# A change to a kernel

A Trainium2 kernel in raw Bass for eight cores. Each change is traced through the code before it is run; then its result is given, and at the end why.

## The inputs

From the reference program:

~~~python
kernel_name = 'mk_cond_resid_d2_seqx_r2_c8b920'
_drawn_inputs = setup_inputs
def setup_inputs(seed: int=0):
    np.random.seed(seed)
    _w = jnp.asarray
    def _rec_inputs():
        import jax
        import jax.numpy as jnp
        _rk = jax.random.key(seed)
        x = 7.22e-05 + 1 * jax.random.normal(jax.random.fold_in(_rk, 1), (8, 512, 1024), jnp.float32)
        _lenS = 512 - jax.random.randint(jax.random.fold_in(_rk, 7), (8,), 0, max(1, 512 // 4) + 1, jnp.int32)
        _lenS2 = 512 - jax.random.randint(jax.random.fold_in(_rk, 8), (8,), 0, max(1, 512 // 4) + 1, jnp.int32)
        cond_2048 = jax.random.bernoulli(jax.random.fold_in(_rk, 11), 0.5063, (8, 1024)).astype(jnp.float32)
        return (x, cond_2048)
    x, cond_2048 = _rec_inputs()
    def _L0_cond_setup():
        import jax, jax.numpy as jnp
        import numpy as np
        NH = 8
        NEG = -1e+30
        key = jax.random.key(seed)
        k1, k2, k3, k4 = jax.random.split(key, 4)
        B, D, T = (4, 512, 1024)
        x = jax.random.normal(k1, (B, D, T), dtype=jnp.float32)
        mask = jax.random.randint(k2, (B, T), 0, 2).astype(jnp.float32)
        lim = float(np.sqrt(6.0 / (D + D)))
        Wq = jax.random.uniform(k3, (D, D), dtype=jnp.float32, minval=-lim, maxval=lim)
        Wo = jax.random.uniform(k4, (D, D), dtype=jnp.float32, minval=-lim, maxval=lim)
        return {'x': x, 'mask': mask, 'Wq': Wq, 'Wo': Wo}
    _L0_cond_all = _L0_cond_setup()
    _L0_cond_in = {k: v for k, v in _L0_cond_all.items() if k in ('Wq', 'Wo')}
    del _L0_cond_all
    def _L1_cond_setup():
        import jax, jax.numpy as jnp
        import numpy as np
        key = jax.random.key(seed)
        k1, k2 = jax.random.split(key)
        B, T, C, K = (4, 2048, 1024, 4)
        x = jax.random.normal(k1, (B, T, C), dtype=jnp.float32)
        w = jax.random.normal(k2, (K, 1, C), dtype=jnp.float32) * 0.1
        return {'x': x, 'w': w}
    _L1_cond_all = _L1_cond_setup()
    _L1_cond_in = {k: v for k, v in _L1_cond_all.items() if k in ()}
    del _L1_cond_all
    return {'x': x, 'cond_2048': cond_2048, 'L0_cond_Wq': _L0_cond_in['Wq'], 'L0_cond_Wo': _L0_cond_in['Wo']}
def setup_inputs(seed=0):
    import zlib
    import numpy as np
    out = dict(_drawn_inputs(seed))
    spreads = {}
    factors = {}
    for name, (base, spread) in spreads.items():
        noise = np.random.default_rng([zlib.crc32(name.encode()), seed]).standard_normal(out[name].shape)
        drawn = base * np.exp(spread * noise) if base else spread * noise
        out[name] = jnp.asarray(drawn.astype(out[name].dtype))
    for name, factor in factors.items():
        out[name] = (out[name] * factor).astype(out[name].dtype)
    return out
~~~

## The kernel

This version passes the check below. Parts that the changes do not touch are left out, as marked.

~~~python
from contextlib import ExitStack
import concourse.bass as bass
from concourse import mybir
F32, F32R, F16, I32 = mybir.dt.float32, mybir.dt.float32r, mybir.dt.float16, mybir.dt.int32
ALU, ACT, AX = mybir.AluOpType, mybir.ActivationFunctionType, mybir.AxisListType
CORES, D, T, HEADS, TAPS = 8, 512, 1024, 8, 8
P = 128
DK = D // HEADS
DC = D // P
PAIRS = HEADS // 2
TT = T // P
SCALE = DK ** -0.5
NEG = -1e30
PAD = TAPS - 1
ROW = PAD + D + TAPS
BANK = 512
SHORT = 576
NT = 5
UNITS = NT * PAIRS
WIDE, HALF = NT * P, SHORT // 2
VALUE_TILES = (0, 1, 2), (3, 4)
X_PAIR, O_BANK, N_BANK, FIFTH = 4, 6, 7, BANK - P
# ... lines 23 to 41 stand in the diff
MEAN_BANK = 6
LAG = 2
DEN_STEP = 2
SHIFT_SPOT = 1, 1
FULL_CONV_STEPS = (2,) * 8
PRODUCT_BUFFERS = 3
FULL_VECTOR_SPOTS = (PAIRS + 1, 0, 1), (PAIRS + 2, 0, 0), (PAIRS + 2, 4, 1)
S0, S1, X0, X1, O, N = SLOTS = range(6)
class Memory:
    pass
class Plan:
    def __init__(self, blocks):
# ... lines 54 to 56 left out
        self.units = [(qb, p) for qb in range(len(blocks)) for p in range(PAIRS)]
        self.n_p, self.n_s = 3, 2
        nt, units = self.nt, range(len(self.units))
        self.use, self.count, self.turn = {}, [0] * len(SLOTS), 0
        for i in range(nt):
            self._add(("T", i), (S0, S1, X0, X1)[i % 4])
        for key in self.opening():
# ... lines 64 to 67 left out
        self.beside = self._beside()
# ... lines 69 to 91 left out
    def _add(self, key, slot=None):
        if key[0] in ("DEN", "RB", "MB"):
# ... lines 94 to 104 left out
    def pieces(self, u):
        heads = [(0, 1)] if u < 2 else [(0,), (1,)]
# ... lines 107 to 111 left out
    def opening(self):
        maxima, following = ([("M", u, piece) for piece in self.pieces(u)] for u in range(2))
# ... lines 114 to 119 left out
    def _beside(self):
        nt, units = self.nt, range(len(self.units))
        beside = {(u, i, late): [] for u in units for i in range(nt) for late in range(2)}
# ... lines 123 to 138 left out
    def maxima_spots(self, u):
        nt, at = self.nt, u - 2
        before = [(at - 1, nt - 1, 1)] if at > 0 else []
        return before + [(at, i, late) for i in range(nt - 2) for late in range(2)]
    def side(self, u, i):
# ... lines 144 to 172 left out
def wait(eng, sem, value):
    if value > 0:
        eng.wait_ge(sem, value)
# ... lines 176 to 204 left out
def take_indices(nc, dve, m, group, found):
    first, end = GROUPS[group]
    dve.wait_ge(m.found, group + 1)
    return nc.vector.tensor_copy(m.token_at[:, first:end], found[:, first:end])
def setup_pool(nc, pool, m):
# ... lines 210 to 215 left out
    nc.gpsimd.memset(m.ident[:], 0.0).then_inc(m.blank, 1)
# ... lines 217 to 220 left out
    nc.gpsimd.memset(m.xg[:, :, 0:PAD], 0.0).then_inc(m.shapes_ready, 1)
# ... lines 222 to 238 left out
        last = nc.tensor.matmul(m.mean_sums[:, c:c + 1], m.mean_row[:, c * P:(c + 1) * P], m.ones[:, 0:1],
                                start=True, stop=True)
# ... lines 241 to 256 left out
        last = nc.tensor.matmul(pos[:, j + 1:TT + 1], m.ones_h[:], m.mask_wide[:, j:j + 1].to_broadcast([P, TT - j]),
                                start=False, stop=True, skip_group_check=True)
# ... lines 259 to 265 left out
def setup_scalar(nc, act, m):
    act.wait_ge(m.shapes_ready, 2)
    nc.scalar.activation(m.ident_r[:], m.ident[:], ACT.Copy).then_inc(m.ident_ready, 1)
    act.wait_ge(m.wq_in, 16)
    nc.scalar.activation(m.wq_hi[:], m.wq_t[:], ACT.Copy).then_inc(m.wq_high, 1)
# ... lines 271 to 319 left out
        last = nc.gpsimd.tensor_tensor(m.wo_lo[:, c, :], m.wo_t[:, c, :], f32(m.wo_hi[:, c, :]), ALU.subtract)
# ... lines 321 to 330 left out
        def sb(name, shape, dt=F32):
            return ctx.enter_context(nc.sbuf_tensor(f"{name}_general", shape, dt))
# ... lines 333 to 338 left out
        r.recip = sb("recip", [P, TT])
# ... lines 340 to 343 left out
def tensor_program(nc, pe, m, r, plan):
# ... lines 345 to 386 left out
    def maxima(u, piece):
        p, (i, a, heads) = plan.units[u][1], piece
        s = claim(("M", u, piece))
        pe.wait_ge(m.q_high, 2 * (p + 1))
        for hh in heads:
            rows = slice(hh * DK, (hh + 1) * DK)
            high = r.q_parts[rows, p, 1, :]
            last = nc.tensor.matmul(s[:, hh, 0:half] if len(heads) > 1 else first_bank(s)[:, 0:half],
                                    high[:, i * P:(i + 1) * P], high[:, a * half:(a + 1) * half], start=True, stop=True)
        filled(last, ("M", u, piece))
# ... lines 397 to 405 left out
    def scores(u, i):
# ... lines 407 to 414 left out
        for n in range(4):
            for hh in range(2):
                rows = slice(hh * DK, (hh + 1) * DK)
# ... lines 418 to 423 left out
    def context(u, i):
        qb, p = plan.units[u]
        nq = plan.blocks[qb][1] - plan.blocks[qb][0]
        if i == 0:
            claim(("O", u))
            pe.wait_ge(m.mean_taken, 1)
            if qb == 0:
                for a in range(2):
                    pe.wait_ge(m.free[plan.slot(("V", p, a))], plan.after(("V", p, a)))
        pe.wait_ge(m.free[plan.slot(("S", u, i))], plan.after(("S", u, i)))
        for hh in range(2):
            last = nc.tensor.matmul(m.psum[O][hh * DK:(hh + 1) * DK, 0:nq],
                                    r.v[:, p, i * P + hh * DK:i * P + (hh + 1) * DK],
                                    r.prob[:, (u * nt + i) % plan.n_p, hh, 0:nq], start=i == 0, stop=i == nt - 1)
        last.then_inc(m.contexts, 1)
# ... lines 439 to 447 left out
    def spread(u):
# ... lines 449 to 459 left out
    def output_rows(j, pairs):
        if pairs[0] == 0:
            claim(("W", j))
        w = bank(("W", j))
        for c in pairs:
            for n, (ct, wo) in enumerate(((r.xt_hi, m.wo_hi), (r.xt_lo, m.wo_hi), (r.xt_hi, m.wo_lo))):
                last = nc.tensor.matmul(w, ct[:, c, j * P:(j + 1) * P], wo[:, c, :],
                                        start=c == 0 and n == 0, stop=c == PAIRS - 1 and n == 2)
        if pairs[-1] == PAIRS - 1:
            filled(last, ("W", j))
# ... lines 470 to 479 left out
    def work(key):
# ... lines 481 to 509 left out
    for key in plan.opening():
        work(key)
    behind = []
# ... lines 513 to 535 left out
def scalar_program(nc, act, m, r, plan):
# ... lines 537 to 555 left out
    def shift(u, hh):
        s = ready(("SH", u, hh))
        row, n = hh * DK, len(plan.tiles(u)) * P
# ... lines 559 to 562 left out
    def probabilities(u, i):
        qb = plan.units[u][0]
        nq = plan.blocks[qb][1] - plan.blocks[qb][0]
        s = ready(("S", u, i))
        step = u * nt + i
        if step >= plan.n_p:
            act.wait_ge(m.contexts, step - plan.n_p + 1)
            act.wait_ge(m.summed, plan.summed(*divmod(step - plan.n_p, nt)))
        drained(nc.scalar.activation(r.prob[:, step % plan.n_p, :, 0:nq], s[:, :, 0:nq], ACT.Exp,
                                     bias=m.tail[:, i:i + 1], scale=SCALE), ("S", u, i))
    def raw_context(u):
# ... lines 574 to 577 left out
        nc.scalar.activation(r.raw[:, u % 2, 0:nq], m.psum[O][:, 0:nq], ACT.Copy).then_inc(m.free[O], 1)
    def high_of_context(u):
# ... lines 580 to 582 left out
        nc.scalar.activation(r.xt_hi[:, p, q0:q1], r.raw[:, u % 2, 0:q1 - q0], ACT.Copy).then_inc(m.ctx_high, 1)
    def mean_values():
        act.wait_ge(m.mean_summed, 1)
        nc.scalar.activation(m.xbar[:], m.mean_sums, ACT.Copy, scale=1.0 / T).then_inc(m.channel_mean, 1)
        act.wait_ge(m.mean_projected, 1)
        nc.scalar.activation(m.mean_hi[:], m.mean_column, ACT.Copy).then_inc(m.mean_high, 1)
    def mean_row():
        s = ready(("MB",))
        drained(nc.scalar.activation(m.mean_row[:], s, ACT.Copy), ("MB",))
    def extra(i):
        if i == 0:
            act.wait_ge(m.wq_low, DC)
            act.wait_ge(m.wo_low, 1)
            act.wait_ge(m.full[N], plan.after(("MB",)))
            act.wait_ge(m.free[N], plan.after(("MB",)))
# ... lines 598 to 601 left out
    def work(key):
        if key[0] == "SH":
            shift(*key[1:])
        elif key[0] == "V":
            copy_values(*key[1:])
        elif key[0] == "Q":
            high_of_projection(*key[1:])
        elif key[0] == "MQ":
            mean_values()
        elif key[0] == "MB":
            mean_row()
# ... lines 613 to 619 left out
    nc.scalar.activation(m.wo_hi[:], m.wo_t[:], ACT.Copy).then_inc(m.wo_high, 1)
    for key in plan.opening():
# ... lines 622 to 635 left out
def vector_program(nc, dve, m, r, plan):
# ... lines 637 to 649 left out
    def low_of_projection(p, a):
# ... lines 651 to 653 left out
        drained(nc.vector.tensor_tensor(low, s[:, 0:half], f32(high), ALU.subtract), ("Q", p, a))
# ... lines 655 to 657 left out
    def maxima(u, piece):
        i, a, heads = piece
        first = plan.tiles(u)[0]
        s = ready(("M", u, piece))
        s = s[:, :, 0:half] if len(heads) > 1 else first_bank(s)[:, 0:half].rearrange("p (o n) -> p o n", o=1)
        drained(nc.vector.tensor_reduce(r.neg_max[:, u % 2, a, heads[0]:heads[-1] + 1, i - first], s, AX.X,
                                        ALU.max, negate=True), ("M", u, piece))
        if piece == plan.pieces(u)[-1]:
            n = len(plan.tiles(u))
            for done in plan.pieces(u)[-2:]:
                dve.wait_ge(m.free[plan.slot(("M", u, done))], plan.after(("M", u, done)))
            if u > 1:
                for hh in range(2):
                    last = ("SH", u - 2, hh)
                    dve.wait_ge(m.full[plan.slot(last)], plan.after(last))
            nc.vector.tensor_tensor(r.neg_row[:, u % 2, 0:2 * n].rearrange("p (h i) -> p h i", h=2),
                                    r.neg_max[:, u % 2, 0, :, 0:n], r.neg_max[:, u % 2, 1, :, 0:n],
                                    ALU.min).then_inc(m.maxima_taken, 1)
    def reciprocals(u):
# ... lines 677 to 680 left out
        drained(nc.vector.reciprocal(r.recip[:, 0:n], s[:, 0:n]), ("DEN", u))
    def normalise(u):
        nq = plan.width(u)
        s = ready(("RB", u))
        dve.wait_ge(m.free[O], plan.after(("O", u)))
# ... lines 686 to 693 left out
    def add_attended(j):
        x, w = m.xg[:, j, PAD:PAD + D], first_bank(ready(("W", j)))
        dve.wait_ge(m.extra_added, j + 1)
        drained(nc.vector.scalar_tensor_tensor(x, w, m.valid[:, j:j + 1], x, ALU.mult, ALU.add), ("W", j))
    def conv_step(j, what):
        n = plan.conv_index[j, what]
        x, y = m.xg[:, j, PAD:PAD + D], m.y[:, j, :]
        wait(dve, m.conv, n)
        if what == "add":
            add_attended(j)
        elif what == 0:
            dve.wait_ge(m.free[plan.slot(("W", j))], plan.after(("W", j)))
# ... lines 706 to 708 left out
        else:
            tap = what - 1
            ins = nc.vector.scalar_tensor_tensor(y, m.xg[:, j, tap:tap + D],
# ... lines 712 to 721 left out
    def work(key):
        if key[0] == "DEN":
            reciprocals(key[1])
        elif key[0] == "RB":
            normalise(key[1])
        elif key[0] == "M":
            maxima(key[1], key[2])
        elif key[0] == "Q":
            low_of_projection(*key[1:])
        elif key[0] == "MQ":
            low_of_mean()
        elif key[0] == "W" and key[3] == PAIRS:
            conv_to(plan.conv_index[key[1], "add"] + 1)
# ... lines 735 to 737 left out
    take_indices(nc, dve, m, len(GROUPS) - 1, m.banks[FOUND_BANKS[-1]]).then_inc(m.indices, 1)
# ... lines 739 to 746 left out
    for key in plan.opening():
# ... lines 748 to 759 left out
def gpsimd_program(nc, pool, m, r, plan):
# ... lines 761 to 772 left out
    pool.wait_ge(m.indices, len(GROUPS))
# ... lines 774 to 776 left out
    pool.wait_ge(m.free[N], plan.after(("MB",)))
# ... lines 778 to 781 left out
    for u, (qb, _) in enumerate(plan.units):
# ... lines 783 to 802 left out
def unit(n):
    return divmod(n, PAIRS)
def joint(n):
    return n >= (NT - 1) * PAIRS
def exps_to(n):
    return 2 * (n + 1) if not joint(n) else 2 * (NT - 1) * PAIRS + n + 1 - (NT - 1) * PAIRS
class Order:
    def __init__(self):
        self.index, self.banks, self.prior = {}, {}, {}
# ... lines 812 to 850 stand in the diff
    def _probabilities(self, n):
        if joint(n):
            return [(("PA", n), (X_PAIR + n % 2,))]
        return [(("PA", n), (X_PAIR,)), (("PV", n), (X_PAIR + 1,))]
# ... lines 855 to 860 stand in the diff
        self.prior[key] = sorted({self.holder[n] for n in regions if n in self.holder})
        self.holder.update({n: key for n in regions})
    def done(self, key):
        return exps_to(key[1]) if key[0] == "S" else self.index[key] + 1
def short_memory(nc, m):
    r = Memory()
    with ExitStack() as ctx:
        def sb(name, shape, dt=F32):
            return ctx.enter_context(nc.sbuf_tensor(f"{name}_short", shape, dt))
        r.xt_hi, r.xt_lo = sb("xt_hi", [P, DC, WIDE], F32R), sb("xt_lo", [P, DC, WIDE], F32R)
        r.q_parts = sb("q_parts", [P, PAIRS, 2, WIDE], F32R)
        r.v = sb("v", [P, PAIRS, WIDE])
        r.prob = sb("prob", [P, 2, 2, SHORT])
        r.turned = sb("turned", [P, 2, WIDE])
        r.ctx_hi, r.ctx_lo = sb("ctx_hi", [P, 2, PAIRS, P], F32R), sb("ctx_lo", [P, 2, PAIRS, P], F32R)
# ... lines 876 to 882 stand in the diff
        r.attended_mean = sb("attended_mean", [P, DC])
        r.tap_diag = [sb("tap_diag", [P, TAPS, P], F32R)]
    return r
def late_memory(nc, m, r):
    with ExitStack() as ctx:
        def sb(name, shape, dt=F32):
            return ctx.enter_context(nc.sbuf_tensor(f"{name}_late", shape, dt))
        r.rows_hi = [sb(f"rows_hi{n}", [P, PAD + D], F32R) for n in range(len(TENSOR_TILES))]
        r.rows_lo = [sb(f"rows_lo{n}", [P, PAD + D], F32R) for n in range(len(TENSOR_TILES))]
        r.tap_diag += [sb(f"tap_diag{n}", [P, TAPS, P], F32R) for n in range(1, len(TENSOR_TILES))]
def short_tensor(nc, pe, m, r, order):
    def claim(key):
        for k in order.prior[key]:
            pe.wait_ge(m.taken[k[0]], order.done(k))
        return m.banks[order.banks[key][0]]
    def taken(key):
        pe.wait_ge(m.taken[key[0]], order.done(key))
    def made(ins, key):
        ins.then_inc(m.made[key[0]], 1)
    def turn(out, rows):
        return nc.tensor.matmul(out, rows, m.ident[:], start=True, stop=True, is_transpose=True)
# ... lines 904 to 910 left out
    def project(p, a):
        q = claim(("Q", p, a))
        cols = slice(a * HALF, (a + 1) * HALF)
        if p == 0:
            pe.wait_ge(m.t_high, 3 if a == 0 else NT)
# ... lines 916 to 926 left out
    def values(p, a):
        v = claim(("V", p, a))
        taken(("Q", p, 1))
        pe.wait_ge(m.ident_ready, 1)
        pe.wait_ge(m.blanked, 1)
        for n, i in enumerate(VALUE_TILES[a]):
            for part in (1, 0):
                last = nc.tensor.matmul(v[:, n * P:(n + 1) * P], r.q_parts[:, p, part, i * P:(i + 1) * P],
                                        m.ident_r[:], start=part == 1, stop=part == 0)
# ... lines 936 to 946 stand in the diff
        for term, (own, other) in enumerate(((1, 1), (1, 0), (0, 1))):
            for a in range(2):
                keys = slice(a * HALF, (a + 1) * HALF)
                flags = {"start": term == 0, "stop": term == 2}
                if joint(n):
                    last = nc.tensor.matmul(s[:, a, 0:HALF], r.last_queries[:, p, own, :],
                                            r.q_parts[:, p, other, keys], **flags)
                else:
                    for hh in range(2):
                        rows = slice(hh * DK, (hh + 1) * DK)
                        last = nc.tensor.matmul(m.pairs[hh][:, a, 0:HALF], r.q_parts[rows, p, own, t * P:(t + 1) * P],
                                                r.q_parts[rows, p, other, keys], **flags)
        made(last, ("S", n))
    def turn_probabilities(key):
        kind, n = key
        s = claim(key)
        hh = 1 if kind == "PV" else 0
        pe.wait_ge(m.exps, exps_to(n) if joint(n) or hh else exps_to(n) - 1)
        for i in range(NT - 1):
# ... lines 966 to 984 stand in the diff
        if t == 0:
            taken(("V", p, 1))
        taken(("PA", n))
        if not joint(n):
            taken(("PV", n))
        pe.wait_ge(m.fifth_taken, n + 1)
        for i in range(NT):
            rows = slice(0, P if i < NT - 1 else DK)
            for hh in range(2):
                if joint(n):
                    probs = r.turned[rows, 0, i * P + hh * DK:i * P + (hh + 1) * DK]
                    out = s[hh * DK:(hh + 1) * DK, 0:DK]
                else:
                    probs, out = r.turned[rows, hh, i * P:(i + 1) * P], s[hh * DK:(hh + 1) * DK, 0:P]
                last = nc.tensor.matmul(out, r.v[rows, p, i * P + hh * DK:i * P + (hh + 1) * DK], probs,
                                        start=i == 0, stop=i == NT - 1)
        made(last, ("O", n))
# ... lines 1002 to 1012 stand in the diff
        if pairs[-1] == PAIRS - 1:
            made(last, ("W", j))
    def convolve_part(j, part):
        turn = TENSOR_TILES.index(j)
        if part:
            pe.wait_ge(m.rows_low, turn + 1)
            rows = r.rows_lo[turn]
        else:
            claim(("C", j))
            pe.wait_ge(m.taps_spread, (turn + 1) * TAPS)
            pe.wait_ge(m.rows_high, turn + 1)
            rows = r.rows_hi[turn]
        y = m.banks[order.banks["C", j][0]]
        for tap in range(TAPS):
            last = nc.tensor.matmul(y, r.tap_diag[turn][:, tap, :], rows[:, tap:tap + D],
                                    start=part == 0 and tap == 0, stop=part == 1 and tap == TAPS - 1)
        if part:
            made(last, ("C", j))
# ... lines 1031 to 1043 left out
    def work(key):
# ... lines 1045 to 1052 left out
        elif key[0] in ("PA", "PV"):
            turn_probabilities(key)
        elif key[0] == "R":
            spread(key[1])
        elif key[0] == "O":
            context(key[1])
        elif key[0] == "MEAN":
            mean_values()
# ... lines 1061 to 1069 stand in the diff
    for key in order.opening:
        work(key)
# ... lines 1072 to 1084 stand in the diff
    output_rows(NT - 1, [3])
    convolve_part(NT - 1, 0)
    convolve_part(NT - 1, 1)
def short_scalar(nc, act, m, r, order):
    next_product = [0]
    def made(key):
        act.wait_ge(m.made[key[0]], order.done(key))
        return m.banks[order.banks[key][0]]
    def taken(ins, key):
        ins.then_inc(m.taken[key[0]], 1)
    def high_of_rows(i):
        s = made(("T", i))
        nc.scalar.activation(r.xt_hi[:, :, i * P:(i + 1) * P], s.rearrange("p (c n) -> p c n", c=DC),
                             ACT.Copy).then_inc(m.t_high, 1)
    def high_of_projection(p, a):
        s = made(("Q", p, a))
        nc.scalar.activation(r.q_parts[:, p, 1, a * HALF:(a + 1) * HALF], s[:, 0:HALF],
                             ACT.Copy).then_inc(m.q_high, 1)
    def copy_values(p, a):
        s, tiles = made(("V", p, a)), VALUE_TILES[a]
        taken(nc.scalar.activation(r.v[:, p, tiles[0] * P:(tiles[-1] + 1) * P], s[:, 0:len(tiles) * P], ACT.Copy),
              ("V", p, a))
    def probabilities(n):
        for hh in range(1 if joint(n) else 2):
            act.wait_ge(m.maxima_taken, exps_to(n) if joint(n) else exps_to(n) - 1 + hh)
            s = m.pairs[order.pair(n) + hh]
            nc.scalar.activation(r.prob[:, n % 2, hh, :].rearrange("p (a k) -> p a k", a=2), s[:, :, 0:HALF], ACT.Exp,
                                 bias=r.neg_max[:, n % 2, hh:hh + 1], scale=-1.0,
                                 accum_out=r.sums[:, n % 2, hh:hh + 1]).then_inc(m.exps, 1)
            if n and hh == 0:
                copy_fifth(n - 1)
    def copy_turned(key):
        taken(nc.scalar.activation(r.turned[:, 0, 0:(NT - 1) * P], made(key), ACT.Copy), key)
    def copy_fifth(n):
        heads = slice(0, 1 if joint(n) else 2)
        nc.scalar.activation(r.turned[0:DK, heads, (NT - 1) * P:NT * P], m.pairs[order.pair(n + 1)][0:DK, heads, FIFTH:BANK],
                             ACT.Copy).then_inc(m.fifth_taken, 1)
    def high_of_context(n):
        t, p = unit(n)
        nq = DK if joint(n) else P
        if t > 1 and p == 0:
            act.wait_ge(m.made["W"], order.done(("W", t - 2)))
        act.wait_ge(m.normalised, n + 1)
        nc.scalar.activation(r.ctx_hi[:, t % 2, p, 0:nq], m.banks[O_BANK][:, 0:nq], ACT.Copy).then_inc(m.ctx_high, 1)
    def channel_means(half):
# ... lines 1130 to 1133 left out
    def high_of_wo(c):
        act.wait_ge(m.wo_in, 16)
        nc.scalar.activation(m.wo_hi[:, c, :], m.wo_t[:, c, :], ACT.Copy).then_inc(m.wo_high, 1)
# ... lines 1137 to 1139 left out
    def spread_tap(turn, tap):
        j = TENSOR_TILES[turn]
        act.wait_ge(m.taps_ready, 1)
        factor = m.xg[:, j, PAD + D + tap:PAD + D + tap + 1] if tap < PAD else m.last_tap[:, j:j + 1]
        nc.scalar.activation(r.tap_diag[turn][:, tap, :], m.ident[:], ACT.Copy,
                             scale=factor).then_inc(m.taps_spread, 1)
    def high_of_attended(j):
        act.wait_ge(m.taken["W"], order.done(("W", j)))
        nc.scalar.activation(r.rows_hi[TENSOR_TILES.index(j)][:], m.xg[:, j, 0:PAD + D],
                             ACT.Copy).then_inc(m.rows_high, 1)
    def product(n):
        j, tap = MADE[n]
        if n == 0:
            act.wait_ge(m.taps_ready, 1)
            act.wait_ge(m.taken["MB"], 1)
        if n >= PRODUCTS:
            act.wait_ge(m.extra_added, EXTRAS.index(MADE[n - PRODUCTS]) + 1)
        rows, factor = ((m.mean_row[:], m.invalid[:, j:j + 1]) if tap is None else
                        (m.xg[:, j, tap:tap + D], m.xg[:, j, PAD + D + tap:PAD + D + tap + 1]))
        nc.scalar.activation(r.product[:, n % PRODUCTS, :], rows, ACT.Copy, scale=factor).then_inc(m.extra_made, 1)
    def last_product(j):
        act.wait_ge(m.extra_added, EXTRAS.index((j, None)) + 1)
# ... lines 1162 to 1169 left out
    def copy_convolved(j):
        s = made(("C", j))
        taken(nc.scalar.activation(m.y[:, j, :], s, ACT.Copy), ("C", j))
    def work(key):
        if key[0] == "Q":
            high_of_projection(*key[1:])
        elif key[0] == "V":
            copy_values(*key[1:])
        elif key[0] == "MB":
            mean_row()
        elif key[0] == "PA":
            copy_turned(key)
    for i in range(NT):
        high_of_rows(i)
# ... lines 1184 to 1213 stand in the diff
def short_vector(nc, dve, m, r, order):
    next_step = [0]
    def made(key):
        dve.wait_ge(m.made[key[0]], order.done(key))
        return m.banks[order.banks[key][0]]
    def taken(ins, key):
        ins.then_inc(m.taken[key[0]], 1)
# ... lines 1221 to 1226 left out
    def low_of_projection(p, a):
        s = made(("Q", p, a))
        dve.wait_ge(m.q_high, order.done(("Q", p, a)))
        low, high = (r.q_parts[:, p, n, a * HALF:(a + 1) * HALF] for n in range(2))
        taken(nc.vector.tensor_tensor(low, s[:, 0:HALF], f32(high), ALU.subtract), ("Q", p, a))
    def last_queries(p):
        dve.wait_ge(m.taken["Q"], order.done(("Q", p, 1)))
        dve.wait_ge(m.blanked, 2)
        for hh in range(2):
            rows = slice(hh * DK, (hh + 1) * DK)
            nc.vector.tensor_copy(r.last_queries[rows, p, :, hh * DK:(hh + 1) * DK],
                                  f32(r.q_parts[rows, p, :, (NT - 1) * P:SHORT])).then_inc(m.last_ready, 1)
    def mean_through_wo(chunks):
# ... lines 1240 to 1244 left out
                                                  r.attended_mean[:, c:c + 1])
        if chunks[-1] == DC - 1:
            taken(last, ("MEAN",))
    def maxima(n, hh):
        dve.wait_ge(m.made["S"], n + 1)
        s = m.pairs[order.pair(n) + hh][:, :, 0:HALF]
        nc.vector.tensor_tensor_reduce(s, s, r.mask_row[:].rearrange("p (a k) -> p a k", a=2), -SCALE, BIG, ALU.add,
                                       ALU.min, r.neg_max[:, n % 2, hh:hh + 1]).then_inc(m.maxima_taken, 1)
    def copy_turned(n):
        taken(nc.vector.tensor_copy(r.turned[:, 1, 0:(NT - 1) * P], made(("PV", n))), ("PV", n))
    def invert(n):
# ... lines 1256 to 1265 stand in the diff
        dve.wait_ge(m.taken["R"], order.done(("R", n)))
        o = made(("O", n))
        if joint(n):
            for hh in range(2):
                rows, cols = (slice(hh * DK, (hh + 1) * DK),) * 2
                last = nc.vector.tensor_tensor(o[rows, 0:DK], o[rows, 0:DK], r.spread[rows, cols], ALU.mult)
# ... lines 1272 to 1280 left out
    def add_attended(j):
        x, w = m.xg[:, j, PAD:PAD + D], made(("W", j))
        dve.wait_ge(m.extra_added, EXTRAS.index((j, None)) + 1)
        taken(nc.vector.scalar_tensor_tensor(x, w, m.valid[:, j:j + 1], x, ALU.mult, ALU.add), ("W", j))
    def low_of_attended(j):
        turn = TENSOR_TILES.index(j)
        dve.wait_ge(m.taken["W"], order.done(("W", j)))
        dve.wait_ge(m.rows_high, turn + 1)
        nc.vector.tensor_tensor(r.rows_lo[turn][:], m.xg[:, j, 0:PAD + D], f32(r.rows_hi[turn][:]),
                                ALU.subtract).then_inc(m.rows_low, 1)
    def conv_step(j, tap):
        x, y = m.xg[:, j, PAD:PAD + D], m.y[:, j, :]
        if tap == PAD:
            if j < NT:
                dve.wait_ge(m.taken["W"], order.done(("W", j)))
            else:
                dve.wait_ge(m.extra_added, EXTRAS.index((j, None)) + 1)
            dve.wait_ge(m.taken["MB"], 1)
            dve.wait_ge(m.wo_low, DC)
            ins = nc.vector.tensor_scalar(y, x, m.last_tap[:, j:j + 1], None, ALU.mult)
        else:
            dve.wait_ge(m.conv, CONV_STEPS.index((j, tap - 1 if tap else PAD)) + 1)
            ins = nc.vector.scalar_tensor_tensor(y, m.xg[:, j, tap:tap + D],
# ... lines 1304 to 1306 left out
    def conv_to(count):
        for step in CONV_STEPS[next_step[0]:count]:
            conv_step(*step)
        next_step[0] = max(next_step[0], count)
    def work(key):
        if key[0] == "Q":
# ... lines 1313 to 1325 stand in the diff
                            ALU.mult).then_inc(m.chain, 1)
    for i in range(NT):
        low_of_rows(i)
    for key in order.opening:
# ... lines 1330 to 1344 stand in the diff
            last_queries(n - PAIRS)
        if n == TAPS_AT:
            for j in range(TT):
                dve.wait_ge(m.rows_in[j], 16)
            dve.wait_ge(m.shapes_ready, 3)
# ... lines 1350 to 1360 stand in the diff
    normalise(UNITS - 1)
    low_of_context(UNITS - 1)
    add_attended(NT - 1)
    low_of_attended(NT - 1)
    conv_to(len(CONV_STEPS))
def short_gpsimd(nc, pool, m, r, order):
# ... lines 1367 to 1369 left out
    def store(j):
        if j in TENSOR_TILES:
            pool.wait_ge(m.taken["C"], order.done(("C", j)))
        elif j in POOL_TILES:
            pool.wait_ge(m.extra_added, EXTRAS.index((j, PAD - 1)) + 1)
        else:
# ... lines 1376 to 1382 stand in the diff
        j, tap = EXTRAS[n]
        x, y = m.xg[:, j, PAD:PAD + D], m.y[:, j, :]
        if n == 0:
            pool.wait_ge(m.taken["MB"], 1)
        if tap == 0:
            pool.wait_ge(m.last_products, POOL_TILES.index(j) + 1)
        if tap:
            pool.wait_ge(m.extra_added, n)
        if (j, tap) in MADE:
            made = MADE.index((j, tap))
            pool.wait_ge(m.extra_made, made + 1)
            more = r.product[:, made % PRODUCTS, :]
        else:
            more = m.mean_row[:]
        to = x if tap is None else y
        ins = nc.gpsimd.tensor_tensor(to, to, more, ALU.add)
# ... lines 1399 to 1405 stand in the diff
    for j in STORES:
        store(j)
    pool.wait_ge(m.stored, 16 * TT)
def cond_attn_conv(nc, x_rows, x, maskT, wqT, woT, wo, out):
    with ExitStack() as ctx:
        def sb(name, shape, dt=F32):
            return ctx.enter_context(nc.sbuf_tensor(name, shape, dt))
        def sem(name):
            return ctx.enter_context(nc.semaphore(name))
        def sems(name, n):
            return [sem(f"{name}{i}") for i in range(n)]
# ... lines 1417 to 1424 left out
        m.ident, m.ident_r = sb("ident", [P, P]), sb("ident_r", [P, P], F32R)
# ... lines 1426 to 1439 left out
        m.pairs = [s[:] for s in two]
        m.banks = [s[:, a, :] for s in two for a in range(2)] + [s[:, :] for s in one]
        m.psum = m.pairs[0:2] + m.banks[X_PAIR:]
        m.mean_column, m.mean_sums = (m.banks[MEAN_BANK][:, n * DC:(n + 1) * DC] for n in range(2))
        m.iotas, m.blank, m.shapes_ready = sem("iotas"), sem("blank"), sem("shapes_ready")
        m.mask_in, m.mask_ready, m.wq_in = sem("mask_in"), sem("mask_ready"), sem("wq_in")
        m.wo_in, m.counted, m.mirrored = sem("wo_in"), sem("counted"), sem("mirrored")
        m.placed, m.count_ready, m.rows_summed = sem("placed"), sem("count_ready"), sem("rows_summed")
        m.mean_summed = sem("mean_summed")
        m.tokens_ready, m.chosen, m.found = sem("tokens_ready"), sem("chosen"), sem("found")
        m.indices, m.chain, m.ident_ready = sem("indices"), sem("chain"), sem("ident_ready")
        m.wq_high, m.wq_low, m.wo_high = sem("wq_high"), sem("wq_low"), sem("wo_high")
        m.wo_low, m.channel_mean, m.ranges_ready = sem("wo_low"), sem("channel_mean"), sem("ranges_ready")
        m.diag_ready, m.t_high, m.q_high = sem("diag_ready"), sem("t_high"), sem("q_high")
        m.ctx_high, m.ctx_low, m.maxima_taken = sem("ctx_high"), sem("ctx_low"), sem("maxima_taken")
        m.contexts, m.summed, m.conv = sem("contexts"), sem("summed"), sem("conv")
        m.stored, m.zeroed, m.taps_ready = sem("stored"), sem("zeroed"), sem("taps_ready")
        m.mean_projected, m.mean_taken = sem("mean_projected"), sem("mean_taken")
        m.mean_high = sem("mean_high")
        m.extra_made, m.extra_added, m.last_products = sem("extra_made"), sem("extra_added"), sem("last_products")
        m.normalised = sem("normalised")
        m.taps_spread, m.rows_high, m.blanked = sem("taps_spread"), sem("rows_high"), sem("blanked")
# ... lines 1462 to 1468 stand in the diff
        m.rows_in = sems("rows_in", TT)
        m.full, m.free = sems("full", len(SLOTS)), sems("free", len(SLOTS))
        with ExitStack() as early:
            def early_sb(name, shape, dt=F32):
                return early.enter_context(nc.sbuf_tensor(name, shape, dt))
            m.choice = early_sb("choice", [P, TT, T], F16)
            m.order_i, m.order_h = early_sb("order_i", [P, T], I32), early_sb("order_h", [P, T], F16)
            m.before = early_sb("before", [P, P], F16)
# ... lines 1477 to 1489 left out
        def _(pe):
# ... lines 1491 to 1493 left out
        def _(act):
# ... lines 1495 to 1497 left out
        def _(dve):
# ... lines 1499 to 1501 left out
        def _(pool):
# ... lines 1503 to 1505 left out
        def _(sp):
# ... lines 1507 to 1522 left out
~~~

## The check

Each version is built for the chip and then run in the instruction-level simulator with its race detector on. The run must end, and the outputs must be finite and agree with the reference within bounds. A version can fail by a data race, a semaphore race, a deadlock, NaN or inf, wrong values, a read of memory that it has not written, or a refusal by the build. The simulator fills memory that was never written with NaN and refuses most reads of bytes that still belong to an earlier tile. The race detector takes semaphore waits and drains, with what follows from them, as order. Queue order serves between TensorE's matmuls and transposes, except in the row-tile case below; on another engine it does not order a compute instruction's write after an earlier compute instruction's read, whatever the distance. It also counts as data races, when nothing orders them, two engines on one PSUM bank and 32-partition quadrant, reads included; two matmuls from different row tiles of one tiling mode into one bank and quadrant; and two Pool instructions in which different Q7 cores both read or both write the same 16 partitions, the cores being counted from each operand's start partition. A wait on an engine's compute instruction covers its earlier compute instructions. Most reads of SBUF or PSUM bytes last written under another tensor's name are refused, padding included.

## Change 1, to the kernel above

~~~diff
--- before.py
+++ after.py
@@ -23,19 +23,17 @@
 KINDS = "T", "Q", "V", "S", "PA", "PV", "X", "R", "O", "W", "C", "F", "MEAN", "MB"
 BIG = 3e38
 CHAIN = 3
-TENSOR_TILES, POOL_TILES = (0, 2, 4), (7,)
-ATTENDED_AT = {0: 7, 2: 14}
-SPREAD_AT = 5, 10, 14
-MEANS_AT, WO_AT, TAPS_AT = (2, 3), (3, 4), 5
+TENSOR_TILES, POOL_TILES = (4,), (7, 0)
+SPREAD_AT, MEANS_AT, WO_AT, TAPS_AT = 9, (1, 2), (3, 4), 5
 TAP_ORDER = (PAD,) + tuple(range(PAD))
-CONV_STEPS = [(j, tap) for tap in TAP_ORDER for j in (5, 6)] + [(j, tap) for j in (1, 3) for tap in TAP_ORDER]
-CONV_BY = 7 * (0,) + (2, 4, 6, 8, 10, 12, 14, 17, 20, 23, 24, 26, 29)
-EXTRAS = [(0, None), (5, None), (6, None), (1, None), (7, None), (2, None)] + [(7, tap) for tap in range(PAD)] + \
-    [(3, None), (4, None)]
+CONV_STEPS = [(j, tap) for tap in TAP_ORDER for j in (5, 6)] + [(j, tap) for j in (1, 2, 3) for tap in TAP_ORDER]
+CONV_BY = 6 * (0,) + (2, 5, 8, 11, 14, 16, 18, 20, 22, 24, 26, 28, 30, 32)
+EXTRAS = [(j, None) for j in (0, 5, 6, 1, 7)] + [(7, tap) for tap in range(PAD)] + [(2, None), (3, None), (4, None)] + \
+    [(0, tap) for tap in range(PAD)]
 MADE = [(j, tap) for j, tap in EXTRAS if j < NT or tap is not None]
 PRODUCTS = 3
-MADE_BY = 5 * (0,) + (2, 3, 4, 5, 6, 7, 8, 9, 10, 11, 12) + 4 * (12,)
-STORES = 0, 7, 5, 6, 2, 1, 4, 3
+MADE_BY = 5 * (0,) + (2, 4, 5, 6, 8, 9, 11, 12, 14, 15, 17, 18, 19, 19, 19)
+STORES = 7, 5, 6, 0, 1, 2, 3, 4
 GROUPS = (0, 1), (1, 3), (3, 5), (5, TT)
 FOUND_BANKS = 3, 1, 3, 1
 WARM = 2, 2, 3, 2
@@ -812,39 +810,34 @@
         self.counts, self.holder = {}, {}
         self.opening = [(("T", 0), (0,)), (("T", 1), (2,)), (("T", 2), (4,)), (("T", 3), (5,)), (("T", 4), (O_BANK,)),
                         (("Q", 0, 0), (N_BANK,)), (("Q", 0, 1), (4,)), (("Q", 1, 0), (5,))]
-        between = {1: [(("Q", 2, 0), (N_BANK,))], 2: [(("Q", 3, 0), (N_BANK,))], 3: [(("V", 3, 0), (N_BANK,))]}
         beside = {0: [(("Q", 1, 1), (O_BANK,)), (("V", 0, 0), (N_BANK,)), (("V", 0, 1), (4,))],
-                  1: [(("Q", 2, 1), (4,))],
-                  2: [(("Q", 3, 1), (4,))],
-                  3: [(("V", 3, 1), (4,))],
-                  4: [(("MEAN",), (N_BANK,))],
-                  5: [(("MB",), (N_BANK,))],
-                  6: [(("W", 0), (N_BANK,))],
-                  8: [(("C", 0), (N_BANK,))],
-                  10: [(("W", 1), (N_BANK,))],
-                  13: [(("W", 2), (N_BANK,))],
-                  15: [(("C", 2), (N_BANK,))],
-                  17: [(("W", 3), (N_BANK,))]}
-        behind = {1: [(("V", 1, 0), (N_BANK,)), (("V", 1, 1), (5,))],
-                  2: [(("V", 2, 0), (N_BANK,)), (("V", 2, 1), (5,))],
-                  3: [(("F",), (N_BANK,))]}
+                  1: [(("Q", 2, 0), (N_BANK,)), (("Q", 2, 1), (O_BANK,)), (("V", 1, 0), (N_BANK,)),
+                      (("V", 1, 1), (4,))],
+                  2: [(("Q", 3, 0), (N_BANK,)), (("Q", 3, 1), (4,)), (("V", 2, 0), (N_BANK,)), (("V", 2, 1), (5,))],
+                  3: [(("V", 3, 0), (N_BANK,)), (("V", 3, 1), (4,)), (("F",), (5,)), (("MEAN",), (N_BANK,))],
+                  4: [(("MB",), (N_BANK,))],
+                  5: [(("W", 0, 0), (N_BANK,)), (("W", 0, 1), None)],
+                  6: [(("W", 0, 2), None), (("W", 0, 3), None)]}
+        for n in range(PAIRS + 3, UNITS):
+            t, p = divmod(n - 3, PAIRS)
+            beside[n] = [(("W", t, p), (N_BANK,) if p == 0 else None)]
         self.units, self.side = [], []
         for key, regions in self.opening:
             self._add(key, regions)
         for n in range(UNITS):
             row = [(("S", n), (0, 1, 2, 3) if not joint(n) else (2 * (n % 2), 2 * (n % 2) + 1))]
+            if n > 1:
+                row += [(("O", n - 2), (O_BANK,))]
             if n:
-                row += self._probabilities(n - 1)[:1] + between.get(n, []) + self._probabilities(n - 1)[1:]
-                row += [(("R", n - 1), (O_BANK,))] + beside.get(n, []) + [(("O", n - 1), (O_BANK,))]
-            else:
-                row += beside.get(n, [])
-            row += behind.get(n, [])
+                row += self._probabilities(n - 1)
+            row += beside[n]
+            if n:
+                row += [(("R", n - 1), (O_BANK,))]
             for key, regions in row:
                 self._add(key, regions)
             self.units.append([key for key, _ in row])
-            self.side.append([key for key, _ in between.get(n, []) + beside.get(n, []) + behind.get(n, [])])
         n = UNITS - 1
-        for key, regions in [(("W", NT - 1), (N_BANK,))] + self._probabilities(n) + \
+        for key, regions in [(("O", n - 1), (O_BANK,))] + self._probabilities(n) + \
                 [(("R", n), (O_BANK,)), (("O", n), (O_BANK,)), (("C", NT - 1), (0,))]:
             self._add(key, regions)
         self.opening = [key for key, _ in self.opening]
@@ -855,6 +848,9 @@
     def pair(self, n):
         return n % 2 if joint(n) else 0
     def _add(self, key, regions):
+        key = key[:2] if key[0] == "W" else key
+        if regions is None:
+            return
         self.index[key] = self.counts.get(key[0], 0)
         self.counts[key[0]] = self.index[key] + 1
         self.banks[key] = regions
@@ -876,7 +872,7 @@
         r.last_queries = sb("last_queries", [P, PAIRS, 2, P], F32R)
         r.mask_row = sb("mask_row", [P, SHORT])
         r.neg_max, r.sums, r.recip = sb("neg_max", [P, 2, 2]), sb("sums", [P, 2, 2]), sb("recip", [P, 2, 2])
-        r.shares, r.spread = sb("shares", [P, 2, P]), sb("spread", [P, P])
+        r.spread = sb("spread", [P, P])
         r.product = m.x_by_channel[:, 0:2, :].rearrange("p c t -> p (c t)")[:, 0:PRODUCTS * D].rearrange(
             "p (n d) -> p n d", d=D)
         r.xbar = sb("xbar", [P, DC])
@@ -936,11 +932,10 @@
         made(last, ("V", p, a))
     def scores(n):
         t, p = unit(n)
+        if n:
+            turn_fifth(n - 1)
         taken(("Q", p, 1))
         claim(("S", n))
-        if n:
-            wait(pe, m.fifth_taken, n - 2)
-            turn_fifth(n - 1)
         if joint(n):
             pe.wait_ge(m.last_ready, 2 * (p + 1))
         s = m.pairs[order.pair(n)]
@@ -966,19 +961,22 @@
             last = turn(s[:, i * P:(i + 1) * P], r.prob[:, n % 2, hh, i * P:(i + 1) * P])
         made(last, key)
     def turn_fifth(n):
-        pe.wait_ge(m.exps, exps_to(n))
+        wait(pe, m.fifth_taken, n if not joint(n + 1) else n - 1)
         for hh in range(1 if joint(n) else 2):
+            pe.wait_ge(m.exps, exps_to(n) if joint(n) else exps_to(n) - 1 + hh)
             last = turn(m.pairs[order.pair(n + 1)][0:DK, hh, FIFTH:BANK], r.prob[:, n % 2, hh, (NT - 1) * P:SHORT])
         return last
     def spread(n):
         s = claim(("R", n))
+        pe.wait_ge(m.inverted, n + 1)
         if joint(n):
-            pe.wait_ge(m.inverted, n + 1)
-            rows = r.recip[:, n % 2, 0:1].to_broadcast([P, P])
+            last = turn(s[:, P:2 * P], r.recip[:, n % 2, 0:1].to_broadcast([P, P]))
         else:
-            pe.wait_ge(m.widened, n + 1)
-            rows = r.shares[:, n % 2, :]
-        made(turn(s[:, P:2 * P], rows), ("R", n))
+            for hh in range(2):
+                last = nc.tensor.matmul(s[hh * DK:(hh + 1) * DK, P:2 * P],
+                                        r.recip[:, n % 2, hh:hh + 1].to_broadcast([P, DK]), m.ident[:],
+                                        start=True, stop=True)
+        made(last, ("R", n))
     def context(n):
         t, p = unit(n)
         s = claim(("O", n))
@@ -1002,11 +1000,11 @@
     def output_rows(j, pairs):
         if pairs[0] == 0:
             claim(("W", j))
-            pe.wait_ge(m.wo_high, DC)
-            pe.wait_ge(m.wo_low, DC)
         w = m.banks[order.banks["W", j][0]]
         for p in pairs:
             pe.wait_ge(m.ctx_low, j * PAIRS + p + 1)
+            pe.wait_ge(m.wo_high, p + 1)
+            pe.wait_ge(m.wo_low, p + 1)
             for n, (ct, wo) in enumerate(((r.ctx_hi, m.wo_hi), (r.ctx_lo, m.wo_hi), (r.ctx_hi, m.wo_lo))):
                 last = nc.tensor.matmul(w, ct[:, j % 2, p, :], wo[:, p, :],
                                         start=p == 0 and n == 0, stop=p == PAIRS - 1 and n == 2)
@@ -1061,9 +1059,7 @@
         elif key[0] == "MB":
             mean_row()
         elif key[0] == "W":
-            output_rows(key[1], range(PAIRS))
-        elif key[0] == "C":
-            convolve_part(key[1], 0)
+            output_rows(key[1], [key[2]])
         elif key[0] == "F":
             search(nc, pe, m, len(GROUPS) - 1, claim(key))
     idle_products(nc, m, WARM[-1])
@@ -1072,13 +1068,11 @@
     for n in range(UNITS):
         for key in order.units[n]:
             work(key)
-        if ("C", 0) in order.units[n] or ("C", 2) in order.units[n]:
-            convolve_part(order.side[n][0][1], 1)
     last = UNITS - 1
-    output_rows(NT - 1, range(2))
+    turn_fifth(last).then_inc(m.made["X"], 1)
+    context(last - 1)
     turn_probabilities(("PA", last))
-    pe.wait_ge(m.fifth_taken, last - 1)
-    turn_fifth(last).then_inc(m.made["X"], 1)
+    output_rows(NT - 1, [1])
     output_rows(NT - 1, [2])
     spread(last)
     context(last)
@@ -1184,30 +1178,23 @@
     for key in order.opening:
         work(key)
     for n in range(UNITS):
+        probabilities(n)
         if n > 1:
             high_of_context(n - 2)
-        probabilities(n)
         for key in order.units[n]:
             work(key)
-        for j, at in ATTENDED_AT.items():
-            if n == at:
-                high_of_attended(j)
-            if n == at + 3:
-                copy_convolved(j)
         if n in MEANS_AT:
             channel_means(MEANS_AT.index(n))
         if n in WO_AT:
             for c in range(2):
-                high_of_wo(DC - 1 - 2 * WO_AT.index(n) - c)
+                high_of_wo(2 * WO_AT.index(n) + c)
         products_to(MADE_BY[n])
-        for turn, at in enumerate(SPREAD_AT):
-            if at <= n < at + 4:
-                for tap in range(2 * (n - at), 2 * (n - at) + 2):
-                    spread_tap(turn, tap)
+        if SPREAD_AT <= n < SPREAD_AT + TAPS:
+            spread_tap(0, n - SPREAD_AT)
     high_of_context(UNITS - 2)
-    copy_turned(("PA", UNITS - 1))
     act.wait_ge(m.made["X"], 1)
     copy_fifth(UNITS - 1)
+    copy_turned(("PA", UNITS - 1))
     high_of_context(UNITS - 1)
     high_of_attended(NT - 1)
     copy_convolved(NT - 1)
@@ -1256,10 +1243,6 @@
         heads = slice(0, 1 if joint(n) else 2)
         dve.wait_ge(m.exps, exps_to(n))
         nc.vector.reciprocal(r.recip[:, n % 2, heads], r.sums[:, n % 2, heads]).then_inc(m.inverted, 1)
-        if not joint(n):
-            dve.wait_ge(m.inverted, n + 1)
-            nc.vector.tensor_copy(r.shares[:, n % 2, :].rearrange("p (h k) -> p h k", h=2),
-                                  r.recip[:, n % 2, :].unsqueeze(2).to_broadcast([P, 2, DK])).then_inc(m.widened, 1)
     def copy_spread(n):
         taken(nc.vector.tensor_copy(r.spread[:], made(("R", n))[:, P:2 * P]), ("R", n))
     def normalise(n):
@@ -1313,13 +1296,11 @@
             low_of_projection(*key[1:])
         elif key[0] == "PV":
             copy_turned(key[1])
-        elif key[0] == "R":
-            copy_spread(key[1])
         elif key[0] == "F":
-            taken(take_indices(nc, dve, m, len(GROUPS) - 1, m.banks[N_BANK]), key)
+            taken(take_indices(nc, dve, m, len(GROUPS) - 1, m.banks[order.banks[key][0]]), key)
         elif key[0] == "MEAN":
             mean_through_wo(range(DC))
-        elif key[0] == "W":
+        elif key[0] == "W" and key[2] == PAIRS - 1:
             add_attended(key[1])
     low_of_wq(nc, dve, m)
     nc.vector.tensor_scalar(r.mask_row[:], m.order_h[:, 0:SHORT], m.rank[:, TT:TT + 1], NEG, ALU.is_ge,
@@ -1330,15 +1311,16 @@
         work(key)
     dve.wait_ge(m.chain, CHAIN + 1)
     for n in range(UNITS):
+        maxima(n, 0)
+        if not joint(n):
+            maxima(n, 1)
         if n > 1:
             normalise(n - 2)
-        maxima(n, 0)
+        for key in order.units[n]:
+            if key[0] != "R":
+                work(key)
         if n > 1:
             low_of_context(n - 2)
-        if not joint(n):
-            maxima(n, 1)
-        for key in order.units[n]:
-            work(key)
         if n == 1:
             choose(nc, dve, m, len(GROUPS) - 1)
         if PAIRS <= n < 2 * PAIRS:
@@ -1350,11 +1332,10 @@
             nc.vector.tensor_scalar(m.last_tap[:], m.xg[:, :, ROW - 1], 1.0, None,
                                     ALU.add).then_inc(m.taps_ready, 1)
             dve.wait_ge(m.taps_ready, 1)
-        for j, at in ATTENDED_AT.items():
-            if n == at:
-                low_of_attended(j)
         conv_to(CONV_BY[n])
         invert(n)
+        if n:
+            copy_spread(n - 1)
     normalise(UNITS - 2)
     low_of_context(UNITS - 2)
     copy_spread(UNITS - 1)
@@ -1376,7 +1357,7 @@
             pool.wait_ge(m.conv, CONV_STEPS.index((j, PAD - 1)) + 1)
         scatter(j)
     def low_of_wo_chunk(c):
-        pool.wait_ge(m.wo_high, DC - c)
+        pool.wait_ge(m.wo_high, c + 1)
         nc.gpsimd.tensor_tensor(m.wo_lo[:, c, :], m.wo_t[:, c, :], f32(m.wo_hi[:, c, :]),
                                 ALU.subtract).then_inc(m.wo_low, 1)
     def extra(n):
@@ -1399,7 +1380,7 @@
         ins.then_inc(m.extra_added, 1)
     pool.wait_ge(m.taken["F"], 1)
     gather(nc, pool, m, len(GROUPS) - 1)
-    for c in reversed(range(DC)):
+    for c in range(DC):
         low_of_wo_chunk(c)
     for n in range(len(EXTRAS)):
         extra(n)
@@ -1462,7 +1443,7 @@
         m.made = {kind: sem(f"made_{kind}") for kind in KINDS}
         m.taken = {kind: sem(f"taken_{kind}") for kind in KINDS if kind not in ("S", "O")}
         m.exps, m.inverted, m.last_ready = sem("exps"), sem("inverted"), sem("last_ready")
-        m.widened, m.fifth_taken = sem("widened"), sem("fifth_taken")
+        m.fifth_taken = sem("fifth_taken")
         m.taken["S"], m.taken["O"] = m.exps, m.ctx_low
         m.rows_low, m.wo_rows_in = sem("rows_low"), sem("wo_rows_in")
         m.x_in = sems("x_in", 2)
~~~

### Trace

1. Hunks, in order.
 - Constants: `TENSOR_TILES` becomes (4,) and `POOL_TILES` (7, 0). `CONV_STEPS`, `EXTRAS`, `MADE_BY` and `STORES` are redrawn.
 - `Order`: a row becomes S(n), O(n-2), PA/PV(n-1), side work, R(n-1). The W key is split into four pairs, and `_add` drops entries whose regions are None.
 - `short_memory`: `r.shares` is removed.
 - PE: `turn_fifth(n-1)` moves before the claim of S(n), with new waits. `spread` uses two matmuls, `output_rows` waits per chunk, and the tail is reordered.
 - Scalar: `probabilities(n)` moves before `high_of_context(n-2)`. The tiles 0 and 2 convolution work goes.
 - Vector: both maxima come first, then `normalise(n-2)`, and `copy_spread(n-1)` comes last. `widened` goes.
 - Pool: the `wo` chunks ascend.

2. Counts. `MADE` holds (0,None), (1,None), seven of tile 7, three of tiles 2 to 4, and seven of tile 0, which makes 19. `MADE_BY` has 5+15 = 20 entries and ends at 19. `CONV_STEPS` has 16+24 = 40 and `CONV_BY` has 6+14 = 20 entries, with the rest finished by the last `conv_to`. For n = 7..19, `divmod(n - 3, PAIRS)` gives W(1,0) to W(4,0), and the tail adds pairs 1, 2 and 3 of tile 4. The counts agree.

3. Are the W keys found? `key[:2]` is indexed only for the entry that has a bank, while the rows keep triples. `output_rows(key[1], [key[2]])` and `key[2] == PAIRS - 1` use them properly. W(0,3) at row 6 waits `ctx_low` 4, given by vector trip 5, so no cycle arises there.

4. Can product (0,0) read `xg[:, 0]` before `add_attended(0)` writes it? Product 12 is made at scalar n = 13, behind `maxima_taken` waits for unit 13. Vector issued `add_attended(0)` at n = 6, and a wait on its later maxima covers it. Ordered. The body that places `last_product` is left out, so its exact place is not judged.

5. The Pool chain: (2,None) is extra 12 and product 9, made by scalar n = 11, and `add_attended(2)` comes at vector n = 14. (7,0) waits `last_products` 1 and (0,0) waits 2. `product(n)` waits on the extra three products earlier. No cycle shows in the printed lines.

6. Bank O: O(n-2) claims after R(n-2), which `copy_spread(n-2)` released at the end of vector trip n-1. R(n-1) claims after O(n-2), hence `ctx_low` n-1. Is that circular? Vector needs for its trip only keys that PE issues before R(n-1), and scalar gives `high_of_context(n-2)` after `probabilities(n)`, which needs only S(n). No cycle. `r.spread` is single, but `copy_spread(n-1)` needs R(n-1), made after PE saw `low_of_context(n-2)`, itself issued after `normalise(n-2)`. That write after read is ordered.

7. `spread` for two heads writes partitions 0–63 and 64–127, columns 128–255 of bank 6, from SBUF `r.recip` and `m.ident`, both fp32. PE may read SBUF and write PSUM, and the column halves start on quadrants. It waits `inverted` n+1, so removing `widened` loses nothing there.

8. Does `turn_fifth` write banks 0 and 1 under a reader? For hh = 0 it waits `exps_to(n) - 1`, so head 0 has left pair 0, and head 1 lives in banks 2 and 3. For n = 5 it waits `fifth_taken` 5, which covers `copy_fifth(4)`. At the boundary, `turn_fifth(15)` waits only 14, because `joint(16)` holds, although it writes pair 0, which `copy_fifth(14)` reads. Is that open? PE already issued R(14) in row 15, whose claim waits `ctx_low` 14. The low part must follow the high part of context 13, which scalar issues after `probabilities(15)` and hence after `copy_fifth(14)`. The wait inside `low_of_context` is left out, but the subtraction needs `ctx_hi`. Later, `turn_fifth(17)` waits 16 and `turn_fifth(19)` waits 18, each covering the previous copy from pair 0. Closed.

9. Next, the SBUF destination of those copies. `r.turned = sb("turned", [P, 2, WIDE])` has one slot per head and none per unit. `copy_fifth(n)` writes `r.turned[0:DK, heads, (NT - 1) * P:NT * P]`, that is partitions 0–63, columns 512–639. `context(n)` reads the same bytes at i = 4, with `rows = slice(0, ... DK)`. The read after write is kept by `pe.wait_ge(m.fifth_taken, n + 1)`. Which line keeps the next copy behind the read?

10. In the old rows O(n-1) closed row n, so S(n+1) and the exps behind it came after the reader on PE. Now row 2 on PE is S(2), O(0), PA(1), PV(1). On scalar, trip 2 begins `probabilities(2)`: wait `maxima_taken` 5, exp of head 0, then `copy_fifth(1)`. Vector's `maxima(2, 0)` waits only `m.made["S"]` ≥ 3, signalled by S(2)'s last matmul, which stands before O(0). So `copy_fifth(1)` is ordered after S(2) but not after `context(0)`, which still has to read fifth tile 0 from the same columns.

11. Could another wait close it? Before `copy_fifth(1)` scalar has passed only trips 0 and 1: exps, Q and V copies, and `copy_turned(("PA", 0))`. None follows O(0). `high_of_context(0)`, which waits `normalised` 1 and would imply O(0), is now issued after `probabilities(2)`. On PE, `context(0)` waits `fifth_taken` ≥ 1, which does not hold off the second copy. The `copy_turned` writes to columns 0–511 are safe, since PA(1) and PV(1) are issued after O(0) and the Trainium skill's TensorE page says matmuls complete in program order. Only the fifth tile is exposed.

12. A middle trip, n = 10: PE issues S(10), O(8), while scalar runs exp 21 and then `copy_fifth(9)` over the tile that O(8) reads. The same holds at n = 19: `copy_fifth(18)` against `context(17)`, head slot 0. In the tail, `context(18)` is issued after `turn_fifth(19)` signals `made["X"]`, on which scalar then does `copy_fifth(19)`: unordered again.

13. The engines run independently and synchronise only through semaphores, as the Trainium skill's architecture page states, so PE's read and ScalarE's write of these SBUF bytes have no order from n = 2 on. The detector needs no bad timing to see this, and no build refusal, deadlock or unwritten read was found ahead of it. The forecast is a data race on `r.turned`, columns 512–639, between `context(n-2)` and `copy_fifth(n-1)`.

Verdict before the run: it fails with a data race (chance of passing: 5 in 100).

### Result

The version failed with a data race.

~~~text
RaceCondition: Single-core race (core 0)
WRITE(turned_short) without proper synchronization with prior op READ(turned_short) which is PE instruction #220, but this WRITE is only synchronized with PE instructions through #211.
Prior Instruction I-362 :  PE Matmult out=[dt.float32@bank6_set:[[512, 64], [1, 128]]] in=[dt.float32@turned_short_set+512:[[1280, 64], [1, 128]], dt.float32@v_short_set+512:[[2560, 64], [1, 64]]] start_tensor_calc=False stop_tensor_calc=True tile_size=(64, 64) tile_position=(0, 0) 
Current Instruction I-3375 : ACT Activation out=[dt.float32@turned_short_set+512:[[1280, 64], [640, 2], [1, 128]]] in=[dt.float32@pair0_set+384:[[1024, 64], [512, 2], [1, 128]], 0, 1, 0] func=ActivationFunctionType.Copy  update:S[fifth_taken]++1
  F
~~~

## Trying a fix

Steps 9 to 11 found it. PE #220 is `context(0)`'s head-0 matmul at i = 4; the refused ACT write is `copy_fifth(1)`, synchronised only through #211, consistent with S(2)'s last matmul. `copy_fifth(n)` must wait for O(n-1). In the tail, `high_of_context(UNITS - 2)` already supplies that.

~~~diff
--- before.py
+++ after.py
@@ -1111,4 +1111,5 @@
         taken(nc.scalar.activation(r.turned[:, 0, 0:(NT - 1) * P], made(key), ACT.Copy), key)
     def copy_fifth(n):
+        wait(act, m.made["O"], n)
         heads = slice(0, 1 if joint(n) else 2)
         nc.scalar.activation(r.turned[0:DK, heads, (NT - 1) * P:NT * P], m.pairs[order.pair(n + 1)][0:DK, heads, FIFTH:BANK],
~~~

A `made["O"]` count of n means `context(n-1)` has finished reading the fifth tile. The new risk is a deadlock: O(n-2) needs `copy_spread(n-2)`, `copy_fifth(n-2)` and the copies of PA(n-2) and PV(n-2), all issued before `maxima(n, 0)` or scalar's wait in trip n, so no cycle appears. No buffer is added. The remaining doubt is a second fault in left-out lines, such as the place of `last_product(0)`. Chance of passing: 83 in 100.

The patched version passed the check.

The run confirms that holding `copy_fifth` behind the earlier O clears the race and brings no deadlock; the patched version was not run on a chip. The patch cures the fault and keeps the new row order. It gives up the overlap of `context(n-2)` with scalar's copy and the head-1 exp queued behind it. "must wait for O(n-1)" holds only while the fifth tile has one slot; a slot per unit parity, as `r.prob` has, is another place to mend.

## Why change 1 failed

A buffer with one slot may be rewritten only once its last reader is known to be done, and the engines synchronise only through semaphores, as the skill states, so a chip could read overwritten probabilities too. In the starting kernel O(n-1) stood in row n, ahead of S(n+1), so the exps of unit n+1 implied that the read was done.

The trace in hindsight. Steps 9 to 11 decided it. False is the end of step 12, that `copy_fifth(19)` is unordered against `context(18)`: scalar issues `high_of_context(UNITS - 2)` first, which waits for `normalised` 19 and so follows `context(18)`. The pair at n = 19, `copy_fifth(18)` against `context(17)`, does stand. Three slips changed nothing. Step 10's "closed row n" misses the `behind` keys that followed O(n-1) in rows 1 to 3. Step 6's claim that vector needs only keys issued before R(n-1) leaves out `copy_spread(n-1)`, which waits for R(n-1) but stands after `low_of_context(n-2)`. Step 11's list of what scalar has passed omits `copy_fifth(0)` and `channel_means(0)`. Step 5 and part of step 8 rested on left-out lines. The pass of the patched version settles the doubts of steps 5 and 6 about a cycle.

To carry over. When a pipeline change moves a consumer one unit later, find for every buffer it reads the order that holds the next writer of the same slot until that consumer has read. Where there is none, add a wait, as here, or enough slots that the order already present covers the next writer.
